# A change to a kernel

A Trainium2 kernel in raw Bass. Each change is traced through the code before it is run; then its result is given, and at the end why.

## The inputs

From the reference program:

~~~python
kernel_name = 'mk_lm_tower_d2_tok_ids256_r4_24e6df'
~~~

The reference program's inputs, by name, type and shape:

~~~text
x: int32 [4, 1024]
L0_tok_W: float32 [64, 4360]
L0_attn_u_w: float32 [192, 64]
L0_attn_u_b: float32 [192]
L0_attn_v_w: float32 [192, 64]
L0_attn_v_b: float32 [192]
L0_attn_o_w: float32 [64, 192]
L0_attn_o_b: float32 [64]
L0_attn_t_w: float32 [64, 64]
L0_attn_t_b: float32 [64]
L0_attn_pos_w: float32 [8, 1]
L0_attn_pos_b: float32 [8]
L0_attn_rpe_lw: float32 [3, 8, 8]
L0_attn_rpe_lb: float32 [3, 8]
L0_attn_out_w: float32 [192, 8]
L0_attn_out_b: float32 [192]
L0_ffn_Wq_pk: float32 [64, 512]
L0_ffn_pk_keys: float32 [2, 64, 8, 32]
L0_ffn_Wq: float32 [64, 512]
L0_ffn_keys_table: float32 [32768, 64]
L0_ffn_values_table: float32 [32768, 64]
L0_ffn_Wo: float32 [512, 64]
L1_attn_Wq: float32 [64, 64]
L1_attn_Wk: float32 [64, 64]
L1_ffn_router_w: float32 [8, 64]
L1_ffn_w1: float32 [8, 64, 64]
L1_ffn_b1: float32 [8, 64]
L1_ffn_w2: float32 [8, 64, 64]
L1_ffn_b2: float32 [8, 64]
~~~

## The kernel

This version passes the check below. Parts that the changes do not touch are left out, as marked.

~~~python
from contextlib import ExitStack
import numpy as np
import concourse.bass as bass
from concourse import mybir
F32 = mybir.dt.float32
F16 = mybir.dt.float16
BF16 = mybir.dt.bfloat16
I32 = mybir.dt.int32
U32 = mybir.dt.uint32
U16 = mybir.dt.uint16
ALU = mybir.AluOpType
ACT = mybir.ActivationFunctionType
AX = mybir.AxisListType.X
P = 128
B, N, D = 4, 1024, 64
NB = N // P
T = B * N
# ... lines 18 to 21 left out
H = 8
DK = 32
NK = 64
TOPK = 16
RECTS = [(0, 1, 16), (1, 1, 8), (2, 2, 5), (4, 4, 3), (8, 8, 1)]
CAND = sum(na * nb for _, na, nb in RECTS)
# ... lines 28 to 33 left out
HP = H // 2
PAIRS = B * HP
TILES = NK * NK // P
HALF = N // 2
SLOT = 64
SLOTS = PAIRS + 6
GROUP = 4
STEPS = NB // GROUP
EIGHTH = 0.5 ** 0.5
FORWARD = [(0, 0), (4, 0), (2, 0), (2, 1), (1, 0), (1, 1), (3, 0), (3, 1)]
PARTS = {0: ("v2",), 4: ("w1",), 2: ("v0", "w0"), 1: ("v1", "w2"), 3: ("v3", "w3")}
INVERSE = [("re", 0), ("re", 4), ("re", 2), ("im", 2), ("re", 1), ("re", 3), ("im", 1), ("im", 3)]
def tower_constants():
# ... lines 47 to 51 left out
    for r, m in FORWARD:
# ... lines 53 to 60 left out
        for i, (re, im) in enumerate(pairs):
            im = np.where(k == 0, (-1.0) ** p[:, None], im)
            for h in range(2):
                rows = slice(h * P, h * P + P)
# ... lines 65 to 83 left out
    later = np.arange(P)[None, :] > np.arange(P)[:, None]
    place = np.arange(CAND)
    rows, cols = [], []
# ... lines 87 to 96 left out
    return {
# ... lines 98 to 103 left out
        "c_pos": np.ascontiguousarray(pos.reshape(2 * NB, P).T),
        "c_mask": np.concatenate([np.where(later, MASKED, 0.0), np.where(later.T, MASKED, 0.0)], 1).astype(np.float32),
        "c_rank": tile(place),
        "c_place": tile(np.stack([rows, cols])),
        "c_renew": tile(np.tile(np.minimum(np.arange(NK), 1), 2)),
        "c_pick": np.concatenate([pick1[:, None, :], pick0[:, 0::3], pick0[:, 1:] - pick0[:, :-1]], 1).reshape(96, 11 * P),
        "c_expert": tile(np.arange(E)),
    }
class Chain:
    def __init__(self, engine, semaphore):
# ... lines 114 to 122 stand in the diff
    def clear(self):
        self.wait()
        self.engine.sem_clear(self.semaphore)
        self.count = 0
def bc(ap, axis, n):
    shape = list(ap.shape)
    return ap.unsqueeze(axis).broadcast_to(shape[:axis] + [n] + shape[axis:])
class Mem:
    def __init__(self, nc, ctx, stage):
        self.nc, self.ctx, self.stage = nc, ctx, stage
    def sb(self, name, shape, dt=F32):
        return self.ctx.enter_context(self.nc.sbuf_tensor(f"{self.stage}_{name}", shape, dt))
    def ps(self, name, shape, dt=F32):
        return self.ctx.enter_context(self.nc.psum_tensor(f"{self.stage}_{name}", shape, dt))
    def sem(self, name):
        return self.ctx.enter_context(self.nc.semaphore(f"{self.stage}_{name}"))
def layernorm_a(dve, chain, x, xc, sq, stat):
    chain.link(dve.tensor_reduce(stat[:, 0, :], x, AX, ALU.add))
    chain.link(dve.tensor_scalar(stat[:, 1, :], stat[:, 0, :], -1.0 / D, None, ALU.mult))
    chain.link(dve.tensor_tensor(xc, x, bc(stat[:, 1, :], 2, D), ALU.add))
    chain.link(dve.tensor_tensor(sq, xc, xc, ALU.mult))
    chain.link(dve.tensor_reduce(stat[:, 2, :], sq, AX, ALU.add))
# ... lines 145 to 150 left out
def embed_stage(nc, a, st):
    with ExitStack() as ctx:
# ... lines 153 to 189 left out
        def _(sp):
            for semaphore in (xnT_ready, uv_ready, xnT_copied, uv_taken):
                sp.sem_inc(semaphore, 1)
# ... lines 193 to 198 left out
        def _(pool):
            pool.wait_ge(ids_in, 16)
            for t in range(TB):
                pool.indirect_dma_start(
                    st["h"][:, t, :], None, a["tok_W"],
                    bass.IndirectOffsetOnAxis(ids[:, t:t + 1].bitcast(U32), 0)).then_inc(embedded[t // NB], 16)
        @block.vector
        def _(dve):
# ... lines 207 to 234 left out
            def layer_b(layer):
# ... lines 236 to 250 left out
                chain.wait()
# ... lines 252 to 254 left out
            for b in range(B):
                blocks = slice(b * NB, (b + 1) * NB)
# ... lines 257 to 266 left out
                dve.tensor_copy(st["xn"][:, blocks, :], xn[:, :, :]).then_inc(xn_ready, 1)
# ... lines 268 to 310 left out
def conv_stage(nc, a, st):
    HALF = B * D1 // 2
    with ExitStack() as ctx:
# ... lines 314 to 353 left out
        def _(sp):
# ... lines 355 to 359 left out
            for s in range(3 * FB):
# ... lines 361 to 369 left out
                else:
                    dst = table[s % 3][:, :].rearrange("p (h c) -> p h c", h=2)[:, :, 0:2 * P]
                    row = src[at:at + P, :].rearrange("p (h c) -> p h c", h=2)[:, :, 0:2 * P]
                    sp.dma_start(dst, row).then_inc(table_in[s % 3], 16)
        @block.tensor
        def _(pe):
# ... lines 376 to 404 left out
            for half in range(2):
                for i, (_, r) in enumerate(INVERSE):
                    s = FB * (1 + half) + i
                    blocks = [2 * g + part for g, (r2, _) in enumerate(FORWARD) if r2 == r for part in range(2)]
                    tab = table[s % 3][:, :].rearrange("p (h i c) -> p h i c", h=2, i=4)
                    pe.wait_ge(table_in[s % 3], 16 * (s // 3 + 1))
                    pe.wait_ge(product_done, blocks[-1] // 2 + 1)
# ... lines 412 to 439 left out
        def _(dve):
            chain = Chain(dve, dve_steps)
            dve.wait_ge(loaded, 80)
            for g, (r, _) in enumerate(FORWARD):
# ... lines 444 to 454 left out
                dve.sem_inc(spec3_ready, 1)
# ... lines 456 to 462 left out
                flat = prod[:, :, :, :].rearrange("p q b c -> p q (b c)")
                chain.mark(dve.tensor_tensor(out_f[:, 2 * g, :], flat[:, 0], flat[:, 1], ALU.subtract))
                chain.link(dve.tensor_tensor(out_f[:, 2 * g + 1, :], flat[:, 2], flat[:, 3], ALU.add))
                dve.sem_inc(product_done, 1)
            chain.clear()
            for half in range(2):
# ... lines 469 to 490 left out
                dve.sem_inc(half_done, 1)
def gate_stage(nc, a, st):
    with ExitStack() as ctx:
# ... lines 494 to 537 left out
        def _(sp):
# ... lines 539 to 542 left out
            sp.dma_start(st["pk_w"][:, :, :], a["pk_w"].rearrange("p (c k) -> p c k", c=HP)).then_inc(keys_in, 16)
            sp.dma_start(st["keys"][:, :, :], a["pk_keys"].rearrange("p (c k) -> p c k", c=HP)).then_inc(keys_in, 16)
# ... lines 545 to 574 left out
        def _(act):
            chain = Chain(act, act_steps)
            def copy_gated(b):
# ... lines 578 to 582 left out
                act.sem_inc(uyT_copied, 1)
# ... lines 584 to 596 left out
        def _(dve):
# ... lines 598 to 614 left out
            for b in range(B):
                blocks = slice(b * NB, (b + 1) * NB)
# ... lines 617 to 623 left out
                chain.link(dve.reciprocal(rms[:, 3, :], rms[:, 2, :]))
                dve.tensor_tensor(zn[:, :, :], z[:, :, :], bc(rms[:, 3, :], 2, D), ALU.mult).then_inc(zn_ready, 1)
                chain.link(dve.tensor_tensor(h1[:, :, :], st["h"][:, blocks, :], st["xn"][:, blocks, :], ALU.add))
                dve.wait_ge(xr_ready, b + 1)
                chain.link(dve.tensor_tensor(xc[:, :, :], h1[:, :, :], xr[:, :, :], ALU.add))
                chain.mark(dve.tensor_copy(st["h"][:, blocks, :], xc[:, :, :]))
# ... lines 630 to 632 left out
                chain.link(dve.reciprocal(stat[:, 1, :], stat[:, 3, :]))
                if b:
                    dve.wait_ge(xnT_ready, b)
                dve.tensor_tensor(xn[:, :, :], h1[:, :, :], bc(stat[:, 1, :], 2, D), ALU.mult).then_inc(xn_ready, 1)
                if b + 1 < B:
                    differ(b + 1)
                if b + 2 < B:
                    gate_rows(b + 2)
            chain.clear()
RING = 2
# ... lines 643 to 649 stand in the diff
SPREAD = -60.0
ATTN_SCALE = float(D) ** -0.5
def area_uses(q):
    t, p = divmod(q, SLOT)
    n = t - 2
    if p >= 40 and 0 <= n < PAIRS:
        k = p - 40
        return (("ST", n, k // 4, k % 4) if k < 8 else ("ST", n, k // 8 - 1, 4 + k % 8),)
    if p >= 16 and 0 <= n < PAIRS:
        return (("S", n, 0, (p - 16) // 2), ("S", n, 1, (p - 16) // 2)) if p % 2 == 0 else ()
# ... lines 660 to 723 left out
def corner_of(tile):
    bank, step = tile % 3, tile // 3
# ... lines 726 to 731 left out
def mixer_stage(nc, a, st, out):
    with ExitStack() as ctx:
        m = Mem(nc, ctx, "mx")
        xnT = st["xnT"]
        cnt = Counts()
# ... lines 737 to 741 left out
        rank = m.sb("rank", [P, CAND])
        rank_h = m.sb("rank_h", [P, CAND], U16)
        place = m.sb("place", [P, 2, CAND])
# ... lines 745 to 754 left out
        S = m.sb("S", [P, GROUP, 4, NK])
        S2 = m.sb("S2", [P, GROUP, 4, NK])
        V = m.sb("V", [P, 2, 2 * GROUP, TOPK])
        VC = m.sb("VC", [P, 2, 2 * GROUP, TOPK])
        I = m.sb("I", [P, 2, 2 * GROUP, TOPK], U32)
        If = m.sb("If", [P, 2, 2 * GROUP, TOPK])
        C = m.sb("C", [P, 2 * GROUP, CAND])
        C2 = m.sb("C2", [P, 2 * GROUP, CAND])
        CI = m.sb("CI", [P, GROUP, CAND], U16)
        FV = m.sb("FV", [P, 2 * GROUP, TOPK])
        FI = m.sb("FI", [P, 2 * GROUP, TOPK], U32)
        hot = [m.sb(f"hot{i}", [P, TOPK, CAND], U16) for i in range(2)]
        row = m.sb("row", [P, GROUP, TOPK])
        top = m.sb("top", [P, 2 * GROUP])
        e_in = m.sb("e_in", [P, 2 * GROUP, TOPK])
        e_out = m.sb("e_out", [P, 2 * GROUP, TOPK])
        e_sum = m.sb("e_sum", [P, 2, 2 * GROUP])
        edge = m.sb("edge", [P, 2, GROUP])
        size = m.sb("size", [P, GROUP])
        power = m.sb("power", [P, GROUP])
        magic = m.sb("magic", [P, GROUP])
        unit = m.sb("unit", [P, GROUP])
        floor = m.sb("floor", [P, GROUP])
        last_at = m.sb("last_at", [P, GROUP])
        last_rank = m.sb("last_rank", [P, GROUP, 2])
        last_v = m.sb("last_v", [P, GROUP, 2])
        last_i = m.sb("last_i", [P, GROUP, 2])
        last_tab = C2[:, :, :].rearrange("p (e s) c -> p e s c", s=2)
        scratch = C2[:, :, :].rearrange("p u c -> p (u c)")
        rank_val, rank_idx = (scratch[:, i * 128:i * 128 + 128].rearrange("p (e s k) -> p e s k", e=GROUP, s=2)
                              for i in range(2))
        upper, lower = (scratch[:, i * 64:i * 64 + 64].rearrange("p (e k) -> p e k", e=GROUP) for i in range(4, 6))
        last_hot = C[:, 0:GROUP, :]
        rank_hot = C[:, GROUP:2 * GROUP, 0:2 * TOPK].rearrange("p e (s k) -> p e s k", s=2)
        order = S2[:, :, 0:2, :]
        near = S2[:, :, 2:4, :]
        rest = order
        PC = m.sb("PC", [P, GROUP, 4, 3, 32], BF16)
        U = [m.sb(f"U{i}", [96, 4, N], BF16) for i in range(2)]
        slot_w = [m.sb(f"slot_w{i}", [P, NB, TOPK]) for i in range(2)]
        slot_i = [m.sb(f"slot_i{i}", [P, NB, TOPK], U32) for i in range(2)]
# ... lines 796 to 798 left out
        G = [m.sb(f"G{i}", [P, TOPK, 2 * D]) for i in range(RING)]
        GT = m.sb("GT", [P, 2 * D, TOPK])
# ... lines 801 to 803 left out
        QT = [m.sb("QTa", [D + 1, N]), m.sb("QTb", [P, N])]
        lanes = (slice(0, D), slice(D, 2 * D))
        bias_row = (slice(D, D + 1), slice(0, 1))
        PT = [m.sb(f"PT{i}", [P, HALF]) for i in range(4)]
        OT = m.sb("OT", [D + 1, HALF])
# ... lines 809 to 815 stand in the diff
        x3 = m.sb("x3", [P, NB, D + 1])
        xT = m.sb("xT", [D + 1, N])
        KT1 = m.sb("KTl1", [D + 1, N])
        QT1 = m.sb("QTl1", [D + 1, N])
# ... lines 820 to 824 left out
        pi = m.sb("pi", [P, NB, E], U32)
# ... lines 826 to 836 left out
        X_ps = m.ps("X", [P, HALF])
# ... lines 838 to 842 left out
        x_taken = m.sem("x_taken")
# ... lines 844 to 855 left out
        e_in_ready = m.sem("e_in_ready")
        e_out_ready = m.sem("e_out_ready")
        near_ready = m.sem("near_ready")
        hi_done = m.sem("hi_done")
        ranks_ready = m.sem("ranks_ready")
        ranks_spread = m.sem("ranks_spread")
        row_ready = m.sem("row_ready")
        rest_ready = m.sem("rest_ready")
# ... lines 864 to 879 left out
        def wait_area_free(engine, index):
            if index >= 2:
                before = cnt.by_area[index - 2]
                if before in cnt.prob:
                    engine.wait_ge(prob_ready, cnt.prob[before] + 1)
                else:
                    engine.wait_ge(scores_taken, cnt.scored[before] + 1)
        def wait_prob_free(engine, index):
            if index >= 4:
                before = cnt.by_prob[index - 4]
                if before in cnt.weigh:
                    engine.wait_ge(weighed, cnt.weigh[before] + 1)
                else:
                    engine.wait_ge(area_ready, cnt.area[("MY", before[1], 0, before[2] * 4 + 3)] + 1)
        @block.sync
        def _(sp):
# ... lines 896 to 917 left out
            for n in range(1, PAIRS):
                for g in range(4):
                    sp.wait_ge(applied, SLOT * (n - 1) + TILES + 8 * (g + 1))
# ... lines 921 to 942 left out
        def _(pe):
            def score_dense(c):
# ... lines 945 to 947 left out
                if tile == 0:
                    pe.wait_ge(x_taken, cnt.x["U", n, 2 * half + 1] + 1)
# ... lines 950 to 954 left out
                step = 1 + eighth // 3 if fresh else 3 + eighth
# ... lines 956 to 977 left out
            def fill_scores(uses):
# ... lines 979 to 982 left out
                if r == 0:
                    pe.wait_ge(x_taken, cnt.x["QQ", n, 1] + 1)
# ... lines 985 to 997 left out
            def fill_area(use):
# ... lines 999 to 1002 left out
                if kind == "ST":
                    group, kb, first, _ = piece(use)
                    if kb == 0:
                        pe.wait_ge(x_taken, cnt.x["neg", n, group] + 1)
# ... lines 1007 to 1013 left out
                if kind == "L1S":
                    if r == 0:
                        pe.wait_ge(x_taken, cnt.x["proj", n, 3] + 1)
# ... lines 1017 to 1019 left out
                if kind == "L1T":
                    group, kb, _, _ = piece(use)
                    if kb == 0:
                        pe.wait_ge(x_taken, cnt.x["l1neg", n, group] + 1)
                    last = pe.matmul(bank[:, :], KT1[:, kb * P:kb * P + P], QT1[:, group * HALF:(group + 1) * HALF],
                                     start=True, stop=True)
                if kind == "HID":
                    if x == 0 and r == 0:
                        pe.wait_ge(x_taken, cnt.x["l2x", n, 1] + 1)
# ... lines 1029 to 1044 left out
            def fill_extra(key):
# ... lines 1046 to 1048 left out
                pe.wait_ge(x_taken, cnt.x[key])
# ... lines 1050 to 1058 left out
                if kind == "U":
                    pe.wait_ge(pc_ready, STEPS * n + key[2] // 2 + 1)
                    flat = X_ps[:, :].bitcast(BF16)
# ... lines 1062 to 1077 left out
                if kind == "neg":
                    if key[2] == 0:
                        pe.wait_ge(scores_taken, cnt.scored["S", n, 1, 3] + 1)
# ... lines 1081 to 1095 left out
                if kind == "proj":
                    if key[2] == 0:
                        pe.wait_ge(x_taken, cnt.x["l1x", n, 1] + 1)
# ... lines 1099 to 1112 left out
                if kind == "l2r":
                    pe.wait_ge(x_taken, cnt.x["l2x", n, 1] + 1)
# ... lines 1115 to 1118 left out
            for q in range(SLOTS * SLOT):
# ... lines 1120 to 1125 left out
                if q == LAST:
                    pe.wait_ge(w_done, PAIRS * SLOT)
# ... lines 1128 to 1145 left out
        def _(act):
# ... lines 1147 to 1172 left out
            def take_extra(key):
# ... lines 1174 to 1177 left out
                if kind == "sim":
                    if STEPS * n + key[2] // 2:
                        act.wait_ge(near_ready, STEPS * n + key[2] // 2)
                    blocks = slice(key[2] % 2 * 2, key[2] % 2 * 2 + 2)
# ... lines 1182 to 1204 left out
                last.then_inc(x_taken, 1)
            def weigh_rows(n, k, r):
                g = NB * n + k
                if r == 2:
                    act.wait_ge(gathered[g % RING], 16 * TOPK * (g // RING + 1))
# ... lines 1210 to 1216 left out
            def T(n, tau, k):
                step = STEPS * n + tau
                if k in (21, 22, 26, 27):
                    e = (21, 22, 26, 27).index(k)
                    if e == 0:
                        act.wait_ge(ranks_ready, step + 1)
                    if 4 * step + e >= 2:
                        act.wait_ge(row_ready, 4 * step + e - 1)
                    act.activation(hot[e % 2][:, :, :], bc(FI[:, 2 * e + 1, :], 2, CAND), ACT.Copy)\
                       .then_inc(ranks_spread, 1)
                if k == 20:
                    act.wait_ge(e_in_ready, step + 1)
                    act.activation(e_out[:, :, :], e_in[:, :, :], ACT.Exp).then_inc(e_out_ready, 1)
                if k == 25:
                    act.wait_ge(near_ready, step + 1)
                    if step:
                        last = divmod(step - 1, STEPS)
                        act.wait_ge(x_ready, cnt.x["U", last[0], 2 * last[1] + 1] + 1)
                    act.activation(PC[:, :, :, 0, :], near.rearrange("p e s (h c) -> p e (s h) c", h=2),
                                   ACT.Copy).then_inc(hi_done, 1)
                if k == 29:
                    act.wait_ge(rest_ready, step + 1)
                    act.activation(PC[:, :, :, 1, :], rest.rearrange("p e s (h c) -> p e (s h) c", h=2),
                                   ACT.Copy).then_inc(mid_done, 1)
# ... lines 1241 to 1273 left out
        def _(dve):
            chain = Chain(dve, dve_steps)
            def constants():
# ... lines 1277 to 1284 left out
                chain.link(dve.tensor_tensor(b2_rows, b2_rows, b2_three[:, :], ALU.subtract))
# ... lines 1286 to 1288 left out
                chain.link(dve.tensor_tensor(b2_rows[64:96, :], b2_rows[64:96, :], b2_three[64:96, :], ALU.subtract))
# ... lines 1290 to 1292 left out
                for rows in (xT[D:D + 1, :], KT[0][D:D + 1, :], KT[1][0:1, :], KT1[D:D + 1, :]):
                    chain.mark(dve.memset(rows, 1.0))
                for kv in KV:
                    for x in range(2):
                        chain.mark(dve.memset(kv[:, :, 3 * D + x * (D + 1):3 * D + x * (D + 1) + 1], 1.0))
                chain.mark(dve.memset(mx[:, :, :], 0.0))
                chain.link(dve.memset(x3[:, :, D:D + 1], 1.0))
                dve.sem_inc(consts_set, 1)
            def mask_dense(c):
# ... lines 1302 to 1347 stand in the diff
                        chain.mark(dve.tensor_tensor(
                            C[:, :, at:at + na * nb].rearrange("p u (x y) -> p u x y", y=nb),
                            bc(VC[:, 0, :, a0:a0 + na], 3, nb), bc(VC[:, 1, :, 0:nb], 2, na), ALU.add))
                        chain.mark(dve.tensor_tensor(
# ... lines 1352 to 1455 stand in the diff
                    dve.tensor_tensor(PC[:, :, :, 2, :], rest.rearrange("p e s (h c) -> p e (s h) c", h=2),
                                      PC[:, :, :, 1, :], ALU.subtract).then_inc(pc_ready, 1)
            def steps_at(r):
                return STEPS_AT.get(r % 32, ())
            def combine(n, k):
                g = NB * n + k
                rows = GT[:, :, :].rearrange("p (c d) r -> p c d r", c=2)
# ... lines 1463 to 1466 left out
                dve.tensor_reduce(both, rows, AX, ALU.add).then_inc(kv_ready, 1)
            def post(n, half):
                blocks = slice(4 * half, 4 * half + 4)
                dve.wait_ge(x_ready, cnt.x["post", n, half] + 1)
                kv = X_ps[:, :].rearrange("p (j d) -> p j d", j=4)
                scale = bc(zr[n % 2][:, blocks], 2, D)
                chain.mark(dve.tensor_tensor(KV[n % 2][:, blocks, 0:D], kv[:, :, 0:D], scale, ALU.mult))
                dve.tensor_tensor(KV[n % 2][:, blocks, 2 * D:3 * D], kv[:, :, D:2 * D], scale, ALU.mult).then_inc(x_taken, 1)
            def pair_maxima(uses):
# ... lines 1476 to 1482 left out
                dve.tensor_reduce(dst, banks[:, :, 0:w], AX, ALU.max).then_inc(scores_taken, 2)
# ... lines 1484 to 1488 left out
            def maxima(use):
# ... lines 1490 to 1492 left out
                dve.tensor_reduce(mx1_part[:, r:r + 1], area[index % 2][:, :], AX, ALU.max).then_inc(scores_taken, 1)
                if r % 8 == 7:
                    dve.wait_ge(scores_taken, cnt.scored[use] + 1)
                    half = slice(r - 7, r + 1, 2), slice(r - 6, r + 1, 2)
                    dve.tensor_tensor(mx1[:, r // 8 * 4:r // 8 * 4 + 4], mx1_part[:, half[0]], mx1_part[:, half[1]],
                                      ALU.max).then_inc(max1_done, 1)
            def project(key, b, group):
                heads = X_ps[:, 0:4 * (D + 1)].rearrange("p (j d) -> p j d", j=4)
# ... lines 1501 to 1514 stand in the diff
                    dve.wait_ge(ln_std, 2 * b + n + 1)
                    chain.link(dve.reciprocal(stat[:, 1, :], stat[:, 3, :]))
                    dve.tensor_tensor(x3[:, :, 0:D], xc[:, :, :], bc(stat[:, 1, :], 2, D), ALU.mult).then_inc(rows_ready, 1)
                if (s, p) == (2, 33):
                    dve.wait_ge(x_ready, cnt.x["l2r", b] + 1)
                    chain.link(dve.tensor_copy(gate[:, :, :], X_ps[:, 0:NB * E].rearrange("p (t e) -> p t e", e=E)))
                    dve.sem_inc(x_taken, 1)
                    chain.link(dve.tensor_reduce(r8[:, 0, :], gate[:, :, :], AX, ALU.max))
                    dve.tensor_tensor(lg[:, :, :], gate[:, :, :], bc(r8[:, 0, :], 2, E), ALU.subtract)\
                       .then_inc(route_in, 1)
                if (s, p) == (2, 37):
                    dve.wait_ge(route_out, b + 1)
                    chain.link(dve.tensor_reduce(r8[:, 1, :], pr[:, :, :], AX, ALU.add))
                    chain.link(dve.reciprocal(r8[:, 0, :], r8[:, 1, :]))
                    chain.link(dve.tensor_tensor(gate[:, :, :], pr[:, :, :], bc(r8[:, 0, :], 2, E), ALU.mult))
                    for t in range(NB):
                        chain.mark(dve.max(pv[:, t, :], gate[:, t, :]))
                    chain.wait()
                if (s, p) == (2, 41):
                    for t in range(NB):
                        chain.mark(dve.max_index(pi[:, t, :], pv[:, t, :], gate[:, t, :]))
                    chain.wait()
                if (s, p) == (2, 45):
# ... lines 1538 to 1540 left out
                    chain.link(dve.reciprocal(r8[:, 1, :], r8[:, 0, :]))
                    for k in range(2):
                        chain.link(dve.tensor_tensor(comb[:, k], bc(expert_id[:, :], 1, NB),
                                                     pif[:, :, k:k + 1].broadcast_to([P, NB, E]), ALU.is_equal))
                        chain.link(dve.tensor_tensor(comb[:, k], comb[:, k],
                                                     pv[:, :, k:k + 1].broadcast_to([P, NB, E]), ALU.mult))
# ... lines 1547 to 1552 stand in the diff
            def experts(use):
                _, b, _, t = use
                index = cnt.area[use]
                dve.wait_ge(area_ready, index + 1)
                dve.tensor_tensor(yw[:, :, :], area[index % 2][:, :].rearrange("p (e d) -> p e d", e=E),
                                  bc(gate[:, t, :], 2, D), ALU.mult).then_inc(scores_taken, 1)
                dve.wait_ge(scores_taken, cnt.scored[use] + 1)
                chain.link(dve.tensor_reduce(sq[:, t, :], yw[:, :, :].rearrange("p e d -> p d e"), AX, ALU.add))
            for q in range(SLOTS * SLOT):
                t, p = divmod(q, SLOT)
# ... lines 1563 to 1571 left out
                key = cnt.x_at.get(divmod(q - 1, SLOT))
                if key is not None:
                    if key[0] == "post":
                        post(key[1], key[2])
                    if key[0] == "Y":
# ... lines 1577 to 1594 stand in the diff
        st = {
            "h": m.sb("h", [P, TB, D]),
            "xnT": m.sb("xnT", [D, T]),
            "pk_w": m.sb("pk_w", [D, HP, P]),
            "keys": m.sb("keys", [P, HP, 4 * NK]),
# ... lines 1600 to 1615 left out
def data_layout(inputs):
    f = {k: np.ascontiguousarray(v) for k, v in inputs.items()}
    row = lambda *v: np.concatenate([f[n].reshape(-1) for n in v])[None, :]
# ... lines 1619 to 1666 left out
~~~

## The check

Each version is built for the chip and then run in the instruction-level simulator with its race detector on. The run must end, and the outputs must be finite and agree with the reference within bounds. A version can fail by a data race, a semaphore race, a deadlock, NaN or inf, wrong values, a read of memory that it has not written, or a refusal by the build. The simulator fills memory that was never written with NaN and refuses most reads of bytes that still belong to an earlier tile.

## Change 1, to the kernel above

~~~diff
--- before.py
+++ after.py
@@ -114,9 +114,10 @@
         self.engine, self.semaphore, self.count = engine, semaphore, 0
     def mark(self, instruction):
         self.count += 1
-        return instruction.then_inc(self.semaphore, 1)
-    def wait(self):
-        self.engine.wait_ge(self.semaphore, self.count)
+        instruction.then_inc(self.semaphore, 1)
+        return self.count
+    def wait(self, upto=None):
+        self.engine.wait_ge(self.semaphore, self.count if upto is None else upto)
     def link(self, instruction):
         self.mark(instruction)
         self.wait()
@@ -643,7 +644,7 @@
 TILE_RING = 6
 LAST = 17 * 64
 STEPS_AT = {0: (0,), 1: (1,), 2: (2,), 3: (3,), 4: (4,), 6: (5,), 7: (6,), 8: (7,), 9: (8,), 10: (9,), 11:
-            (10,), 12: (12,), 14: (13,), 15: (14,), 16: (15,), 17: (16,), 18: (17,), 19: (18,), 20: (19, 20),
+            (10,), 12: (12,), 14: (13,), 15: (14,), 16: (15,), 17: (16,), 18: (17,), 19: (18,), 20: (19,),
             22: (21,), 23: (22,), 24: (23,), 25: (24,), 26: (25,), 27: (26,), 28: (27,), 30: (28, 29), 31: (30,
             31)}
 HUGE = 1.0e30
@@ -809,7 +810,6 @@
         mx = m.sb("mx", [P, 2, D + 4])
         mx_part = m.sb("mx_part", [P, 2, NB])
         rz = m.sb("rz", [P, 4])
-        o_new = m.sb("o_new", [P, 4, D])
         xc = m.sb("xc", [P, NB, D])
         sq = m.sb("sq", [P, NB, D])
         stat = m.sb("stat", [P, 4, NB])
@@ -1302,46 +1302,50 @@
                 dve.wait_ge(p_done, c + 1)
                 dve.scalar_tensor_tensor(W[c % TILE_RING][:, :], D_ps[c % 3][:, :], 0.0, W[c % TILE_RING][:, :],
                                          ALU.is_ge, ALU.mult).then_inc(w_done, 1)
-            def T(n, tau, k):
+            def T(n, tau, k, other_work):
                 step = STEPS * n + tau
                 par = n % 2
                 blocks = slice(GROUP * tau, GROUP * tau + GROUP)
                 seat = lambda ap, j, ks: ap[:, j % 4 // 2, j // 4 * 2 + j % 2, ks]
                 lo8, hi8 = slice(0, 8), slice(8, 16)
+                chain.wait()
                 if k in (0, 1):
                     dve.wait_ge(x_taken, cnt.x["sim", n, 2 * tau + k] + 1)
                     for j in range(8 * k, 8 * k + 8):
                         chain.mark(dve.max(seat(V, j, lo8), S[:, j // 4, j % 4, :]))
-                    chain.wait()
                 if 2 <= k < 7:
                     for j in range(16 * (k - 2) // 5, 16 * (k - 1) // 5):
                         if j % 2:
                             chain.mark(dve.max_index(seat(I, j, lo8), seat(V, j, lo8), S[:, j // 4, j % 4, :]))
                         chain.mark(dve.match_replace(S2[:, j // 4, j % 4, :], seat(V, j, lo8), S[:, j // 4, j % 4, :], LOWEST))
-                    chain.wait()
                 if k in (7, 8):
                     for j in range(8 * k - 56, 8 * k - 48):
                         chain.mark(dve.max(seat(V, j, hi8), S2[:, j // 4, j % 4, :]))
-                    chain.wait()
                 if k in (9, 10):
                     for j in range(8 * k - 71, 8 * k - 64, 2):
                         chain.mark(dve.max_index(seat(I, j, hi8), seat(V, j, hi8), S2[:, j // 4, j % 4, :]))
+                if k == 12:
+                    edges = chain.mark(dve.scalar_tensor_tensor(edge[:, :, :], V[:, :, 0::2, TOPK - 1], -1.0,
+                                                                V[:, :, 0::2, 0], ALU.mult, ALU.max))
+                    floats = chain.mark(dve.tensor_copy(If[:, :, 1::2, :], I[:, :, 1::2, :]))
+                    chain.wait(edges)
+                    sized = chain.mark(dve.tensor_tensor(size[:, :], edge[:, 0, :], edge[:, 1, :], ALU.max))
+                    chain.mark(dve.tensor_copy(VC[:, :, 1::2, :], V[:, :, 1::2, :]))
+                    chain.wait(sized)
+                    powers = chain.mark(dve.tensor_scalar(power[:, :].bitcast(U32), size[:, :].bitcast(U32), 0x7F800000,
+                                                          None, ALU.bitwise_and))
+                    chain.wait(floats)
+                    chain.mark(dve.tensor_scalar(If[:, 1, 1::2, :], If[:, 1, 1::2, :], float(NK), None, ALU.mult))
+                    chain.wait(powers)
+                    magics = chain.mark(dve.tensor_scalar(magic[:, :], power[:, :], 2.0 ** -80, 12.0, ALU.max, ALU.mult))
+                    chain.mark(dve.tensor_scalar(floor[:, :], power[:, :], 2.0 ** -80, -2.0, ALU.max, ALU.mult))
+                    chain.mark(dve.tensor_scalar(unit[:, :], power[:, :], 2.0 ** -80, 2.0 ** -21, ALU.max, ALU.mult))
+                    shift = bc(bc(magic[:, :], 1, 2), 3, TOPK)
+                    chain.wait(magics)
+                    chain.mark(dve.tensor_tensor(VC[:, :, 0::2, :], V[:, :, 0::2, :], shift, ALU.add))
+                    other_work()
                     chain.wait()
-                if k == 12:
-                    chain.mark(dve.tensor_copy(If[:, :, 1::2, :], I[:, :, 1::2, :]))
-                    chain.mark(dve.scalar_tensor_tensor(edge[:, :, :], V[:, :, 0::2, TOPK - 1], -1.0, V[:, :, 0::2, 0],
-                                                        ALU.mult, ALU.max))
-                    chain.link(dve.tensor_copy(VC[:, :, 1::2, :], V[:, :, 1::2, :]))
-                    chain.mark(dve.tensor_scalar(If[:, 1, 1::2, :], If[:, 1, 1::2, :], float(NK), None, ALU.mult))
-                    chain.link(dve.tensor_tensor(size[:, :], edge[:, 0, :], edge[:, 1, :], ALU.max))
-                    chain.link(dve.tensor_scalar(power[:, :].bitcast(U32), size[:, :].bitcast(U32), 0x7F800000, None,
-                                                 ALU.bitwise_and))
-                    chain.mark(dve.tensor_scalar(magic[:, :], power[:, :], 2.0 ** -80, 12.0, ALU.max, ALU.mult))
-                    chain.mark(dve.tensor_scalar(floor[:, :], power[:, :], 2.0 ** -80, -2.0, ALU.max, ALU.mult))
-                    chain.link(dve.tensor_scalar(unit[:, :], power[:, :], 2.0 ** -80, 2.0 ** -21, ALU.max, ALU.mult))
-                    shift = bc(bc(magic[:, :], 1, 2), 3, TOPK)
-                    chain.link(dve.tensor_tensor(VC[:, :, 0::2, :], V[:, :, 0::2, :], shift, ALU.add))
-                    chain.link(dve.tensor_tensor(VC[:, :, 0::2, :], VC[:, :, 0::2, :], shift, ALU.subtract))
+                    chain.mark(dve.tensor_tensor(VC[:, :, 0::2, :], VC[:, :, 0::2, :], shift, ALU.subtract))
                 if k == 13:
                     at = 0
                     for a0, na, nb in RECTS:
@@ -1352,104 +1356,124 @@
                             CI[:, :, at:at + na * nb].rearrange("p u (x y) -> p u x y", y=nb),
                             bc(If[:, 0, 1::2, a0:a0 + na], 3, nb), bc(If[:, 1, 1::2, 0:nb], 2, na), ALU.add))
                         at += na * nb
-                    chain.wait()
                 if k == 14:
                     for u in range(2 * GROUP):
                         chain.mark(dve.max(FV[:, u, lo8], C[:, u, :]))
-                    chain.wait()
                 if k in (15, 16):
                     for u in range(GROUP * (k - 15), GROUP * (k - 14)):
                         if u % 2:
                             chain.mark(dve.max_index(FI[:, u, lo8], FV[:, u, lo8], C[:, u, :]))
                         chain.mark(dve.match_replace(C2[:, u, :], FV[:, u, lo8], C[:, u, :], LOWEST))
-                    chain.wait()
                 if k == 17:
                     for u in range(2 * GROUP):
                         chain.mark(dve.max(FV[:, u, hi8], C2[:, u, :]))
-                    chain.wait()
                 if k == 18:
                     for u in range(2 * GROUP):
-                        chain.mark(dve.max_index(FI[:, u, hi8], FV[:, u, hi8], C2[:, u, :]))
+                        found = dve.max_index(FI[:, u, hi8], FV[:, u, hi8], C2[:, u, :])
+                        if u < 2 * GROUP - 1:
+                            chain.mark(found)
+                    found.then_inc(ranks_ready, 1)
+                if k == 19:
+                    dve.wait_ge(ranks_ready, step + 1)
+                    last_ats = chain.mark(dve.tensor_copy(last_at[:, :], FI[:, 0::2, TOPK - 1]))
+                    tops = chain.mark(dve.tensor_tensor(top[:, :], FV[:, :, TOPK - 1], FV[:, :, 0], ALU.subtract))
+                    chain.wait(last_ats)
+                    hots = chain.mark(dve.tensor_tensor(last_hot, bc(last_at[:, :], 2, CAND), bc(rank[:, :], 1, GROUP),
+                                                        ALU.is_equal))
+                    chain.wait(tops)
+                    tops = chain.mark(dve.scalar_tensor_tensor(top[:, :], top[:, :], SPREAD, FV[:, :, 0], ALU.max,
+                                                               ALU.add))
+                    chain.wait(hots)
+                    tabs = chain.mark(dve.tensor_tensor(last_tab, bc(last_hot, 2, 2), bc(place[:, :, :], 1, GROUP),
+                                                        ALU.mult))
+                    chain.wait(tops)
+                    tops = chain.mark(dve.tensor_tensor(top[:, 0::2], top[:, 0::2], magic[:, :], ALU.add))
+                    other_work()
+                    chain.wait(tops)
+                    tops = chain.mark(dve.tensor_tensor(top[:, 0::2], top[:, 0::2], magic[:, :], ALU.subtract))
+                    chain.wait(tabs)
+                    chain.mark(dve.tensor_reduce(last_rank[:, :, :], last_tab, AX, ALU.add))
+                    chain.wait(tops)
+                    dve.tensor_tensor(e_in[:, :, :], FV[:, :, :], bc(top[:, :], 2, TOPK), ALU.subtract)\
+                       .then_inc(e_in_ready, 1)
+                if k == 21:
+                    chain.mark(dve.tensor_tensor(rank_hot, bc(last_rank[:, :, :], 3, TOPK),
+                                                 bc(bc(rank[:, 0:TOPK], 1, 2), 1, GROUP), ALU.is_equal))
+                    other_work()
                     chain.wait()
-                    dve.sem_inc(ranks_ready, 1)
-                if k == 19:
-                    chain.mark(dve.tensor_copy(last_at[:, :], FI[:, 0::2, TOPK - 1]))
-                    chain.link(dve.tensor_tensor(top[:, :], FV[:, :, TOPK - 1], FV[:, :, 0], ALU.subtract))
-                    chain.link(dve.scalar_tensor_tensor(top[:, :], top[:, :], SPREAD, FV[:, :, 0], ALU.max, ALU.add))
-                    chain.link(dve.tensor_tensor(top[:, 0::2], top[:, 0::2], magic[:, :], ALU.add))
-                    chain.link(dve.tensor_tensor(top[:, 0::2], top[:, 0::2], magic[:, :], ALU.subtract))
-                    dve.tensor_tensor(e_in[:, :, :], FV[:, :, :], bc(top[:, :], 2, TOPK), ALU.subtract)                       .then_inc(e_in_ready, 1)
-                if k == 20:
-                    chain.link(dve.tensor_tensor(last_hot, bc(last_at[:, :], 2, CAND), bc(rank[:, :], 1, GROUP),
-                                                 ALU.is_equal))
-                    chain.link(dve.tensor_tensor(last_tab, bc(last_hot, 2, 2), bc(place[:, :, :], 1, GROUP), ALU.mult))
-                    chain.link(dve.tensor_reduce(last_rank[:, :, :], last_tab, AX, ALU.add))
-                if k == 21:
-                    chain.link(dve.tensor_tensor(rank_hot, bc(last_rank[:, :, :], 3, TOPK),
-                                                 bc(bc(rank[:, 0:TOPK], 1, 2), 1, GROUP), ALU.is_equal))
                     chain.link(dve.tensor_tensor(rank_val, rank_hot,
                                                  V[:, :, 0::2, :].rearrange("p s e k -> p e s k"), ALU.mult))
                     chain.link(dve.tensor_reduce(last_v[:, :, :], rank_val, AX, ALU.add))
-                    chain.link(dve.tensor_tensor(rank_idx, V[:, :, 0::2, :].rearrange("p s e k -> p e s k"),
-                                                 bc(last_v[:, :, :], 3, TOPK), ALU.is_gt))
-                    chain.link(dve.tensor_reduce(last_i[:, :, :], rank_idx, AX, ALU.add))
-                    chain.link(dve.scalar_tensor_tensor(last_i[:, :, :], last_rank[:, :, :], 1.0, last_i[:, :, :],
+                    later = chain.mark(dve.tensor_tensor(rank_idx, V[:, :, 0::2, :].rearrange("p s e k -> p e s k"),
+                                                         bc(last_v[:, :, :], 3, TOPK), ALU.is_gt))
+                    chain.mark(dve.tensor_tensor(order, S[:, :, 0::2, :], bc(last_v[:, :, :], 3, NK), ALU.subtract))
+                    chain.wait(later)
+                    later = chain.mark(dve.tensor_reduce(last_i[:, :, :], rank_idx, AX, ALU.add))
+                    chain.mark(dve.tensor_tensor(near, S[:, :, 0::2, :], bc(last_v[:, :, :], 3, NK), ALU.is_equal))
+                    chain.wait(later)
+                    chain.mark(dve.scalar_tensor_tensor(last_i[:, :, :], last_rank[:, :, :], 1.0, last_i[:, :, :],
                                                         ALU.add, ALU.subtract))
                 if k == 22:
                     twins = near.rearrange("p e s k -> p e (s k)")
-                    chain.mark(dve.tensor_tensor(order, S[:, :, 0::2, :], bc(last_v[:, :, :], 3, NK), ALU.subtract))
-                    chain.link(dve.tensor_tensor(near, S[:, :, 0::2, :], bc(last_v[:, :, :], 3, NK), ALU.is_equal))
-                    chain.link(dve.tensor_tensor(near[:, :, :, 0], near[:, :, :, 0], last_i[:, :, :], ALU.subtract))
+                    chain.mark(dve.tensor_tensor(near[:, :, :, 0], near[:, :, :, 0], last_i[:, :, :], ALU.subtract))
+                    other_work()
+                    chain.wait()
                     for e in range(GROUP):
                         chain.mark(dve.tensor_tensor_scan(twins[:, e, :], renew[:, :], twins[:, e, :], 0.0, ALU.mult, ALU.add))
                     chain.wait()
                     flat = order.rearrange("p e s k -> p e (s k)")
-                    chain.link(dve.scalar_tensor_tensor(flat, flat, HUGE, twins, ALU.mult, ALU.subtract))
+                    chain.mark(dve.scalar_tensor_tensor(flat, flat, HUGE, twins, ALU.mult, ALU.subtract))
                 if k == 23:
-                    chain.mark(dve.tensor_tensor(near, S[:, :, 0::2, :], bc(bc(floor[:, :], 2, 2), 3, NK), ALU.max))
+                    floors = chain.mark(dve.tensor_tensor(near, S[:, :, 0::2, :], bc(bc(floor[:, :], 2, 2), 3, NK), ALU.max))
                     for side in range(2):
                         chain.mark(dve.tensor_scalar(order[:, :, side, :], order[:, :, side, :], (1.0, 0.0)[side], -1.0,
                                                      ALU.min, ALU.max))
-                    chain.wait()
+                    chain.wait(floors)
                     for e in range(GROUP):
                         chain.mark(dve.tensor_scalar(near[:, e, :, :], near[:, e, :, :], magic[:, e:e + 1],
                                                      magic[:, e:e + 1], ALU.add, ALU.subtract))
-                    chain.wait()
                 if k == 24:
                     for e in range(GROUP):
                         chain.mark(dve.scalar_tensor_tensor(near[:, e, :, :], order[:, e, :, :], unit[:, e:e + 1],
                                                             near[:, e, :, :], ALU.mult, ALU.add))
+                    other_work()
                     chain.wait()
-                    chain.link(dve.tensor_tensor(near[:, :, 0, :], near[:, :, 0, :], bc(top[:, 0::2], 2, NK), ALU.subtract))
-                    dve.sem_inc(near_ready, 1)
+                    dve.tensor_tensor(near[:, :, 0, :], near[:, :, 0, :], bc(top[:, 0::2], 2, NK), ALU.subtract)\
+                       .then_inc(near_ready, 1)
                 if k == 28:
                     dve.wait_ge(hi_done, step + 1)
-                    chain.link(dve.tensor_tensor(rest.rearrange("p e s (h c) -> p e (s h) c", h=2),
-                                                 near.rearrange("p e s (h c) -> p e (s h) c", h=2),
-                                                 PC[:, :, :, 0, :], ALU.subtract))
-                    dve.sem_inc(rest_ready, 1)
+                    dve.tensor_tensor(rest.rearrange("p e s (h c) -> p e (s h) c", h=2),
+                                      near.rearrange("p e s (h c) -> p e (s h) c", h=2),
+                                      PC[:, :, :, 0, :], ALU.subtract).then_inc(rest_ready, 1)
                 if k in (25, 26, 27, 29):
                     e = min(k - 25, 3)
                     ranks = hot[e % 2][:, :, :]
                     dve.wait_ge(ranks_spread, 4 * step + e + 1)
-                    chain.link(dve.tensor_tensor(ranks, ranks, bc(rank_h[:, :], 1, TOPK), ALU.is_equal))
+                    chain.mark(dve.tensor_tensor(ranks, ranks, bc(rank_h[:, :], 1, TOPK), ALU.is_equal))
+                    other_work()
+                    chain.wait()
                     chain.link(dve.tensor_tensor(ranks, ranks, bc(CI[:, e, :], 1, TOPK), ALU.mult))
                     pairs = ranks.rearrange("p r c -> p (r c)").bitcast(U32).rearrange("p (r c) -> p r c", r=TOPK)
                     dve.tensor_reduce(row[:, e, :], pairs, AX, ALU.add).then_inc(row_ready, 1)
                 if k == 30:
                     dve.wait_ge(e_out_ready, step + 1)
-                    chain.link(dve.tensor_reduce(e_sum[:, 0, :], e_out[:, :, :], AX, ALU.add))
-                    chain.link(dve.reciprocal(e_sum[:, 1, :], e_sum[:, 0, :]))
+                    sums = chain.mark(dve.tensor_reduce(e_sum[:, 0, :], e_out[:, :, :], AX, ALU.add))
+                    dve.wait_ge(row_ready, 4 * step + 4)
+                    uppers = chain.mark(dve.scalar_tensor_tensor(upper[:, :, :], row[:, :, :], 65536.0, row[:, :, :],
+                                                                 ALU.is_ge, ALU.mult))
+                    chain.wait(sums)
+                    sums = chain.mark(dve.reciprocal(e_sum[:, 1, :], e_sum[:, 0, :]))
+                    chain.wait(uppers)
+                    lowers = chain.mark(dve.tensor_tensor(lower[:, :, :], row[:, :, :], upper[:, :, :], ALU.subtract))
+                    other_work()
+                    chain.wait(lowers)
+                    lowers = chain.mark(dve.scalar_tensor_tensor(lower[:, :, :], upper[:, :, :], 1.0 / 65536,
+                                                                 lower[:, :, :], ALU.mult, ALU.add))
+                    chain.mark(dve.tensor_tensor(slot_w[par][:, blocks, :], e_out[:, 1::2, :],
+                                                 bc(e_sum[:, 1, 1::2], 2, TOPK), ALU.mult))
                     chain.mark(dve.tensor_copy(zr[par][:, blocks], e_sum[:, 1, 0::2]))
-                    chain.link(dve.tensor_tensor(slot_w[par][:, blocks, :], e_out[:, 1::2, :],
-                                                 bc(e_sum[:, 1, 1::2], 2, TOPK), ALU.mult))
-                    dve.wait_ge(row_ready, 4 * step + 4)
-                    chain.link(dve.scalar_tensor_tensor(upper[:, :, :], row[:, :, :], 65536.0, row[:, :, :],
-                                                        ALU.is_ge, ALU.mult))
-                    chain.link(dve.tensor_tensor(lower[:, :, :], row[:, :, :], upper[:, :, :], ALU.subtract))
-                    chain.link(dve.scalar_tensor_tensor(lower[:, :, :], upper[:, :, :], 1.0 / 65536, lower[:, :, :],
-                                                        ALU.mult, ALU.add))
                     base = float((HP + n % HP) * NK * NK)
+                    chain.wait()
                     dve.tensor_scalar(slot_i[par][:, blocks, :], lower[:, :, :], base, None, ALU.add).then_inc(slot_ready, 1)
                 if k == 31:
                     dve.wait_ge(mid_done, step + 1)
@@ -1501,14 +1525,19 @@
                 rows = st["h"][:, b * NB + 4 * group:b * NB + 4 * group + 4, :]
                 dve.wait_ge(x_ready, cnt.x[key] + 1)
                 chain.link(dve.reciprocal(rz[:, :], heads[:, :, D]))
-                chain.link(dve.tensor_tensor(o_new[:, :, :], heads[:, :, 0:D], bc(rz[:, :], 2, D), ALU.mult))
-                dve.sem_inc(x_taken, 1)
-                chain.link(dve.tensor_tensor(rows, rows, o_new[:, :, :], ALU.add))
+                for j in range(4):
+                    added = dve.scalar_tensor_tensor(rows[:, j, :], heads[:, j, 0:D], rz[:, j:j + 1], rows[:, j, :],
+                                                     ALU.mult, ALU.add)
+                    if j < 3:
+                        chain.mark(added)
+                added.then_inc(x_taken, 1)
             def F(b, s, p):
                 n = s // 2
                 if (s, p) == (0, 11) and b:
                     dve.wait_ge(out_stored, 16 * b)
                 if (s, p) in ((0, 11), (2, 22)):
+                    chain.wait()
+                    dve.wait_ge(x_taken, cnt.x[("l1y", b, 1) if n else ("Y", HP * b + HP - 1, 1, 1)] + 1)
                     layernorm_a(dve, chain, st["h"][:, b * NB:(b + 1) * NB, :], xc[:, :, :], sq[:, :, :], stat)
                     dve.tensor_copy(stat[:, 0, :], stat[:, 2, :]).then_inc(ln_var, 1)
                 if (s, p) in ((0, 14), (2, 25)):
@@ -1547,6 +1576,7 @@
                     chain.link(dve.tensor_tensor(comb[:, 0], comb[:, 0], comb[:, 1], ALU.add))
                     chain.link(dve.tensor_tensor(gate[:, :, :], comb[:, 0], bc(r8[:, 1, :], 2, E), ALU.mult))
                 if (s, p) == (3, 17):
+                    chain.wait()
                     chain.link(dve.tensor_tensor(sq[:, :, :], sq[:, :, :], x3[:, :, 0:D], ALU.add))
                     dve.tensor_tensor(out_sb[:, :, :], sq[:, :, :], st["h"][:, b * NB:(b + 1) * NB, :], ALU.add)\
                        .then_inc(out_ready, 1)
@@ -1577,18 +1607,22 @@
                         project(key, key[1] // HP, key[3])
                     if key[0] == "l1y":
                         project(key, key[1], key[2])
+                c = q - SLOT
+                masked = []
+                def mask_of_position():
+                    if 0 <= c + 3 < PAIRS * SLOT and not masked:
+                        mask_dense(c + 3)
+                        masked.append(c + 3)
                 n, r = divmod(q - 3, SLOT)
                 if 0 <= n < PAIRS:
                     for k in steps_at(r):
-                        T(n, r // 32, k)
+                        T(n, r // 32, k, mask_of_position)
                 n, r = divmod(q - 8 - SLOT, SLOT)
                 if 0 <= n < PAIRS and r % 8 == 0:
                     combine(n, r // 8)
                 if 0 <= t - 6 < 4 * B:
                     F((t - 6) // 4, (t - 6) % 4, p)
-                c = q - SLOT
-                if 0 <= c + 3 < PAIRS * SLOT:
-                    mask_dense(c + 3)
+                mask_of_position()
 def tower(nc, a, out, stages=99, probe=None):
     with ExitStack() as ctx:
         m = Mem(nc, ctx, "st")
~~~

### Trace

1. The hunks in order.
 - `Chain`: `mark` now returns the count, and `wait` takes `upto`.
 - `STEPS_AT`: slot 20 loses step 20.
 - `o_new` is removed.
 - `T` gains `other_work` and a leading `chain.wait()`, and trailing waits go. Steps 12, 19, 21, 22, 24 and 30 are reordered. Step 20 is folded into 19, and parts of 22 move into 21. `ranks_ready`, `near_ready` and `rest_ready` now ride on instructions.
 - `project`: four `scalar_tensor_tensor` write `rows` straight from `X_ps`, and the last one carries `x_taken`.
 - `F`: a `chain.wait()` and an `x_taken` wait before the layernorm, and a `chain.wait()` at (3,17).
 - The main loop: `mask_dense(c + 3)` may run inside `T`, once per position.

2. `Chain`. Is `wait(upto)` met by the wrong increment? In step 12 `edges` is count m+1 and `floats` is m+2. `chain.wait(edges)` asks for m+1. All increments of this semaphore come from Vector instructions, and the Trainium skill's PSUM page calls the Vector queue strict FIFO. A later increment therefore does not stand in for an earlier one. No printed caller uses the old return of `mark` as an instruction.

3. Step 12 by hand.
 - `edge` at m+1, `floats` m+2, wait m+1, `size` reads `edge` at m+3, `VC` odd m+4.
 - Wait m+3, `power` m+5. Wait m+2, `If` is scaled in place m+6.
 - Wait m+5, `magic` m+7, `floor` m+8, `unit` m+9. Wait m+7, `VC` even m+10.
 - Then the mask, a full wait, and the subtraction m+11.
 Every read follows a wait that covers its writer. Step 13 reads `VC` and `If` after the leading `chain.wait()`.

4. Steps 0 to 10 and 13 to 17 lose their trailing waits. Each next `T` call starts with `chain.wait()`, so `V`, `I`, `S2`, `C`, `C2` and `FV` are ordered from one step to the next. `combine`, `post`, `project` and the mask read none of the arrays left pending; `post` reads `zr`, which step 30 waits for.

5. Step 18. The first seven `max_index` are marked; the eighth carries `ranks_ready` only. May ScalarE read `FI[:, 1, hi8]` early? ScalarE waits `ranks_ready >= step + 1`, which the last instruction of the FIFO raises on completion. The same reliance is visible in `post`, where the first read of `X_ps` is only marked and the second instruction frees the bank with `x_taken`. On the Vector side step 19 has `dve.wait_ge(ranks_ready, step + 1)` for the eighth, and the leading wait for the seven.

6. Step 19 by hand, base m.
 - `last_at` m+1, `top` m+2. Wait m+1, `last_hot` m+3 over `C[:, 0:4]`, whose readers were steps 14 to 16.
 - Wait m+2, `top` clamp m+4. Wait m+3, `last_tab` m+5 over all of `C2`. The last reader of `C2` is step 18's `max_index`, covered by the wait on `ranks_ready`.
 - Wait m+4, add m+6, mask, wait m+6, subtract m+7. Wait m+5, reduction m+8. Wait m+7, `e_in`.
 - `e_in` was read by the previous Exp, whose `e_out_ready` the previous step 30 waited for. This closes.

7. Removing 20 from `STEPS_AT`: does it also remove ScalarE's `if k == 20`, which raises `e_out_ready`? If ScalarE took its `k` from this table, step 30 would wait for ever. `steps_at` is defined inside the Vector function, after its `T`, and the table skips slots 5, 13, 21 and 29, where `combine` falls with `q - 3` = 5 mod 8. The table therefore looks like the Vector engine's own. ScalarE's calling lines are left out, so this remains a small doubt.

8. Steps 21 and 22. `rank_hot` reads `last_rank`, covered by the leading wait. `rank_val` at words 0 to 127 of `C2` overwrites `last_tab` after its reduction. `order` and `near` are now written in step 21. Their old `S2` contents were last read in steps 7 to 10, and the previous step's ScalarE reads finished before `hi_done` and `mid_done`, which steps 28 and 31 wait for. `near` is complete by the leading wait of step 22. The scans come after a full wait, and `flat` after another.

9. Steps 23, 24 and 28. `wait(floors)` covers `near` before the magic rounding. The `order` clamps are covered by step 24's leading wait. `near_ready` rides on the last write, after `chain.wait()` covered the four others. Step 28's `rest` write is unmarked, but its reader in step 31 comes after `mid_done`, which follows `rest_ready` through ScalarE.

10. Steps 25 to 27, 29 and 30. The `is_equal` is waited for before the multiplication. In step 30: sums m+1, `upper` m+2 after `row_ready` 4·step+4, reciprocal m+3, `lower` m+4. `wait(lowers)` at m+4 also covers the reciprocal before `slot_w`. A full wait precedes `slot_i`, so `slot_ready` covers `slot_w` too.

11. `project`. Operands: one PSUM tensor (`heads`), one SBUF tensor, and a `[P, 1]` fp32 scalar; that is one PSUM tensor input, as the PSUM page of the Trainium skill allows. `rz` is linked. Is the fourth write of `rows`, outside the chain, ordered with the next projection? The tensor engine waits `x_taken >= cnt.x[key]` before the next fill, and the Vector engine then waits `x_ready`. That path covers it, and the reuse of `rz` as well.

12. `F` at (0,11) waits for `("Y", 4b + 3, 1, 1)`, and at (2,22) for `("l1y", b, 1)`. `project` takes `key[3]` or `key[2]` as the group, so the key forms agree. The old code read the same `h` rows at these positions with no further wait, so the projection must already be issued; the wait adds no new cycle. (3,17) reads `h` after that.

13. The mask. Positions with steps (28, 29) and (30, 31) call it from 29 and 30; `masked` stops a second one, and the trailing call serves the rest. The order of tiles stays one per position.

14. Can the earlier mask close a cycle? In step 19 at `q` = 23 mod 32 it waits for `p_done` of tile `q - 61` before `e_in_ready`. ScalarE's Exp waits for `e_in_ready`, so ScalarE must have issued that tile's `p_done` work earlier. The same holds in step 24 against ScalarE's 25 (`near_ready`), and in steps 25 and 26 against its 26 and 27 (`row_ready`). At `q` = 64n+61 tile 64n needs `U` of half 0, whose `pc_ready` came at `q` = 64n+34, so the data are long ready. Half 1 starts at 64n+93, after `pc_ready` at 64n+66. ScalarE's and the tensor engine's dispatch order is left out. Six `W` buffers and three `D_ps` banks suit a pipeline running ahead, but do not prove it.

15. Weighing. No printed line shows an uncovered read, an illegal operand or an ambiguous wait. The riskiest new access is the read of `FI` after an increment on the last `max_index` alone; the FIFO and the `post` precedent close it. What remains is a possible deadlock through the moved mask or ScalarE's step 20, resting on lines not shown. The forecast is a pass.

Verdict before the run: it passes the check (chance of passing: 76 in 100).

### Result

The version passed the check. It also gave the right result on a Trainium2 chip.

## Why change 1 passed

A near version failed with a data race:

~~~text
RaceCondition: Single-core race (core 0)
READ(st_h) without proper synchronization with prior op WRITE(st_h) which is DVE instruction #7961, but this READ is only synchronized with DVE instructions through #7960.
Prior Instruction I-40001 : DVE TensorScalarPtr out=[dt.float32@st_h_set+1472:[[2048, 128], [1, 64]]] in=[dt.float32@mx_X_set+195:[[512, 128], [1, 64]], dt.float32@mx_rz_set+3:[[4, 128], [1, 1]], dt.float32@st_h_set+1472:[[2048, 128], [1, 64]]] op0=AluOpType.mult reverse0=False op1=AluOpType.add reverse1=False apply_transpose=False is_tensor_scalar_addr=False is_scalar_tensor_tensor=True is_tensor_tensor_scan=False negate_second_output=False  update:S[mx_x_taken]++1
[cut]
~~~

From that version to this one:

~~~diff
--- before.py
+++ after.py
@@ -1538,4 +1538,5 @@
                 if (s, p) in ((0, 11), (2, 22)):
                     chain.wait()
+                    dve.wait_ge(x_taken, cnt.x[("l1y", b, 1) if n else ("Y", HP * b + HP - 1, 1, 1)] + 1)
                     layernorm_a(dve, chain, st["h"][:, b * NB:(b + 1) * NB, :], xc[:, :, :], sq[:, :, :], stat)
                     dve.tensor_copy(stat[:, 0, :], stat[:, 2, :]).then_inc(ln_var, 1)
~~~

It could most easily have broken in `project`. `o_new` is gone, and the residual is now written by four `scalar_tensor_tensor` into `rows`. Only `if j < 3: chain.mark(added)` counts on the chain; the fourth write carries `added.then_inc(x_taken, 1)` alone. The `chain.wait()` in `F` therefore does not cover that write unless a later Vector instruction is marked on the chain before it.

The line that keeps it right is `dve.wait_ge(x_taken, cnt.x[("l1y", b, 1) if n else ("Y", HP * b + HP - 1, 1, 1)] + 1)`, placed before `layernorm_a` reads `st["h"]`.

The near version lacks only that line. Its message names I-40001, which updates `S[mx_x_taken]`. `mx_X_set+195` is 3·65, `mx_rz_set+3` is j = 3, and `st_h_set+1472` is 23·64, so the block is 23 (b = 2, group 1). The write is DVE #7961, and the read is synchronized only through #7960, likely the j = 2 write. The reader is cut from the message; it is likely `tensor_reduce(stat[:, 0, :], x, AX, ALU.add)`.

The rule comes from the message, and the Trainium skill's VectorE page agrees: on the Vector engine a same-engine read after a write needs synchronization, here a semaphore wait. In the earlier kernel `chain.link(dve.tensor_tensor(rows, rows, o_new[:, :, :], ALU.add))` protected this read.

The trace in hindsight. The forecast was right, but the deciding line was only half credited. Step 11 saw that the fourth write is "outside the chain" and tested it only against the next projection. Step 12 checked the wait's keys and possible cycles, without saying that this wait alone orders the write of block 23 with the layernorm read. Step 15 ranked the `FI` read as riskiest; the near run shows the `h` read failing.

The chain counts of steps 3, 6 and 10, and the positions 64n+34, 64n+61, 64n+66 and 64n+93, come out the same.

Steps 7 and 14 rested on ScalarE and tensor engine dispatch lines left out; the pass settles both deadlock doubts. Steps 2 and 5 inferred completion order from the queue being FIFO.

To carry over. When the last write of a group moves from a chain semaphore to a hand-off semaphore, check every later reader on the same engine: a wait on the chain no longer covers that write unless a later compute instruction of that engine is marked on the chain before the wait, so without one the reader needs a wait on the hand-off, another wait from which its completion follows, or an explicit drain.
